# A change to a kernel

A Trainium2 kernel in raw Bass. Each change is traced through the code before it is run; then its result is given, and at the end why.

## The inputs

The reference program's inputs, by name, type and shape:

~~~text
x: float32 [3125, 256]
src: int32 [50000]
dst: int32 [50000]
edge_weight: float32 [50000]
L0_gnn_weight1: float32 [64, 256]
L0_gnn_weight2: float32 [64, 256]
L0_gnn_gamma: float32 [256]
L0_gnn_beta: float32 [256]
L0_ffn_W_gat: float32 [256, 16]
L0_ffn_att_src: float32 [4, 4]
L0_ffn_att_dst: float32 [4, 4]
L0_ffn_b_gat: float32 [16]
L0_ffn_ln_gamma: float32 [16]
L0_ffn_ln_beta: float32 [16]
L0_ffn_W1: float32 [4, 256, 512]
L0_ffn_b1: float32 [4, 512]
L0_ffn_W2: float32 [4, 512, 256]
L0_ffn_b2: float32 [4, 256]
L0_ffn_edge_index: int32 [2, 32768]
L1_gnn_W_qkv: float32 [256, 768]
L1_gnn_b_qkv: float32 [768]
L1_gnn_W_out: float32 [256, 256]
L1_gnn_b_out: float32 [256]
L1_ffn_gate_w: float32 [256, 16]
L1_ffn_gate_b: float32 [16]
L1_ffn_w1: float32 [16, 256, 512]
L1_ffn_b1: float32 [16, 512]
L1_ffn_w2: float32 [16, 512, 256]
L1_ffn_b2: float32 [16, 256]
L1_ffn_gamma: float32 [256]
L1_ffn_beta: float32 [256]
~~~

## The kernel

This version passes the check below. Parts that the changes do not touch are left out, as marked.

~~~python
from contextlib import ExitStack
import concourse.bass as bass
from concourse import mybir
F32 = mybir.dt.float32
BF16 = mybir.dt.bfloat16
I32 = mybir.dt.int32
F16 = mybir.dt.float16
ALU = mybir.AluOpType
ACT = mybir.ActivationFunctionType
AX = mybir.AxisListType.X
P = 128
N = 3125
# ... lines 13 to 31 left out
NI = 4 * IB
GI = 16
NGI = NI // GI
IU = 112
NU = 4 * IU
NGU = NU // GI
# ... lines 38 to 40 left out
KZ = 4
VR = 16
JS, CT, CB = 12, 2, 6
NBK = NGI - 2 * CT
# ... lines 45 to 49 left out
QT = 4
# ... lines 51 to 53 left out
class Count:
    def __init__(self, eng, sem):
        self.eng, self.sem, self.base, self.n, self.start = eng, sem, 0, 0, 0
    def inc(self, ins):
        ins.then_inc(self.sem, 1)
        self.n += 1
    def wait(self):
        if not (isinstance(self.base, int) and self.base + self.n == 0):
# ... lines 62 to 65 left out
    def at(self, i, per):
        if isinstance(i, int) and i == 0:
# ... lines 68 to 72 left out
def loop(eng, trips, body, first=0):
    body(first)
    if trips > first + 1:
        with eng.Fori(first + 1, trips) as i:
            body(i)
def zero(i):
    return isinstance(i, int) and i == 0
def row(tile, t):
    return tile[:, bass.ds(t, 1), :].rearrange("p a d -> p (a d)")
def table_rows(tab):
    return tab.rearrange("(t p) f -> p t f", p=P)
def kernel_body(nc, x, src, dst, edge_weight, g0_w1, g0_w2, g0_gamma, g0_beta, f0_wgat,
# ... lines 85 to 105 left out
        def sem(name):
            own_sems.append(nc.alloc_semaphore(name=name + tag))
            return own_sems[-1]
# ... lines 109 to 112 left out
    def hold(eng, sem, value):
        if isinstance(value, int):
            eng.wait_ge(sem, value)
        else:
            name = str(eng.engine)
            if name not in ticks:
                ticks[name] = top.enter_context(nc.semaphore("tick_" + name.split(".")[-1]))
            eng.wait_ge(sem, value)
            eng.sem_inc(ticks[name], 1)
    with top:
# ... lines 123 to 125 left out
        ones = keep_sb(top, "ones", [P, P])
# ... lines 127 to 142 left out
        def start_phase():
            ctx, sb, ps, sem = phase()
            with ctx:
# ... lines 146 to 148 left out
                with nc.Block() as block:
# ... lines 150 to 154 left out
                    def _(dve):
                        c = Count(dve, made)
                        c.inc(v.memset(X[:, NT - 1, :], 0.0))
                        c.inc(v.memset(ones[:, :], 1.0))
# ... lines 159 to 162 left out
                        for tile, op in ((ident, ALU.is_equal), (upper, ALU.is_ge), (below, ALU.is_lt)):
                            c.seq(v.tensor_scalar(tile[:, :], iota_free[:, :], iota_part[:, :], None, op))
        def items_phase(srcI, dlI, wI, tile_row, key_rows, nbrU, dlN, tile_u, goal_rows, zeros, XN, xn_table):
            ctx, sb, ps, sem = phase()
            with ctx:
# ... lines 168 to 201 left out
                with nc.Block() as block:
# ... lines 203 to 211 left out
                    def _(act):
                        def root(g):
                            act.wait_ge(stats, (g + 1) * GT)
                            a.activation(sd[:, group(g)], mv[:, group(g), 1], ACT.Sqrt, bias=eps_col[:, :]).then_inc(rooted, 1)
# ... lines 216 to 249 left out
                    def _(dve):
# ... lines 251 to 274 left out
                        c.inc(v.tensor_scalar(odds[:, :], ones[:, :], oddf[:, 0:1], None, ALU.mult))
# ... lines 276 to 302 left out
                        for k in range(4):
                            c.inc(v.tensor_scalar(pick[:, k, :], chunk_f[:, :], pc[:, k:k + 1], None, ALU.is_equal))
# ... lines 305 to 312 left out
                        c.inc(v.tensor_copy(srcI[:, :], psI[1][:, 0:NI]))
# ... lines 314 to 328 left out
                        for k in range(4):
                            c.inc(v.tensor_scalar(pick2[:, k, :], chunk_2[:, :], pc[:, k:k + 1], None, ALU.is_equal))
# ... lines 331 to 354 left out
                    def _(pe):
                        pe.wait_ge(below_t, 1)
                        nc.tensor.matmul(psS[:, NT:2 * NT - 1], odds[:, :], under_t[:, :], start=True, stop=True)
                        nc.tensor.matmul(psS[:, 0:NT - 1], ones[:, :], under_t[:, :], start=True, stop=True).then_inc(summed, 1)
                        pe.wait_ge(spread_s, 1)
                        for k in range(4):
                            ins = nc.tensor.matmul(psT[:, k * IB:(k + 1) * IB], ones[0:IB, :], spread[0:IB, k, :], start=True, stop=True)
# ... lines 362 to 372 left out
                        for k in range(4):
                            ins = nc.tensor.matmul(psU[:, k * IU:(k + 1) * IU], ones[0:IU, :], spread2[0:IU, k, :], start=True, stop=True)
# ... lines 375 to 384 left out
        def run_flags(dve, c, dstf, nextf, NJ, keep, pen, cont, tmp):
            c.seq(v.memset(keep[:, 0:1], 0.0))
            c.seq(v.tensor_tensor(keep[:, 1:NJ], dstf[:, 1:NJ], dstf[:, 0:NJ - 1], ALU.is_equal))
            c.seq(v.tensor_scalar(pen[:, :], keep[:, :], 1.0, BIG, ALU.subtract, ALU.mult))
            c.seq(v.tensor_tensor(tmp[:, 0:1], dstf[:, NJ - 1:NJ], nextf[:, :], ALU.is_equal))
# ... lines 390 to 473 left out
        def gnn0_phase(srcI, dlI, wI, tile_row, key_rows, XN, tile_u, goal_rows, H, gam, bet,
                       keyC, lo, hi, carried, first, endrow, none_row, firstrow, pay_out):
            ctx, sb, ps, sem = phase()
            with ctx:
# ... lines 478 to 481 left out
                kb, same = sb("kb", [P, 2, GI, P]), sb("same", [P, 2, GI, P])
                hot = sb("hot", [P, 2, GI, P])
                of_units = lambda t: t.rearrange("p s i e -> p (s i e)")[:, 0:NGU * PW].rearrange("p (g w) -> p g w", w=PW)
                wide, pens = of_units(kb[:, :, :, :]), of_units(same[:, :, :, :])
# ... lines 486 to 500 left out
                psB, psV, psR = ps("psB", [P, 2, QT, P]), ps("psV", [P, 2, 2, D]), ps("psR", [P, 512])
# ... lines 502 to 507 left out
                iotas, onesies, histed, splits, equals, looked, selected, spots, gathered, sorted_, cleared = (
                    sem(n) for n in ("iotas", "onesies", "histed", "splits", "equals", "looked", "selected", "spots", "gathered", "sorted", "cleared"))
                Bs, Vs = sb("Bs", [P, 2, QT, P]), sb("Vs", [P, VR, D])
# ... lines 511 to 516 stand in the diff
                added = [sem(f"added{k}") for k in range(NTAB)]
                ready, chain, built, ranked, weighed, b_done, b_out, expanded, rows_out, placed = (
                    sem(n) for n in ("ready", "chain", "built", "ranked", "weighed", "b_done", "b_out", "expanded", "rows_out", "placed"))
                minus = {(1, 0), (2, 0), (3, 0), (2, 1), (3, 2), (1, 3)}
# ... lines 521 to 526 stand in the diff
                        def keys(m, s, z):
                            at = bass.ds(m * GI + z * (GI // KZ), GI // KZ)
                            sp.dma_start(kb[:, s, z * (GI // KZ):(z + 1) * (GI // KZ), :].rearrange("p i e -> p (i e)"),
                                         key_rows[at, :].rearrange("i e -> (i e)").partition_broadcast(P)).then_inc(kb_in[s], 16)
                        for m in range(2):
                            for z in range(KZ):
                                keys(m, m, z)
                        def sort_keys(k, s):
                            sp.dma_start(keyB[:, s, :, :].rearrange("p j e -> p (j e)"),
                                         sort_tabs[0][bass.ds(k * JS * P, JS * P)].partition_broadcast(P)).then_inc(keyB_in[s], 16)
                        def sort_lows(k, s):
                            sp.dma_start(lowB[:, s, :, :].rearrange("p j e -> p (j e)"),
                                         sort_tabs[1][bass.ds(k * JS * P, JS * P)].partition_broadcast(P)).then_inc(lowB_in[s], 16)
# ... lines 540 to 546 left out
                                    sp.dma_start(Ht[64 * (ra % 2):64 * (ra % 2) + 64, ra // 2, 64 * cb:64 * cb + 64],
                                                 wd[:, 64 * comp:64 * comp + 64]).then_inc(h_in, 16)
                        sp.dma_start(gam[:, :], g0_gamma.rearrange("(m p) -> p m", p=P), allow_slow_non_contiguous=True).then_inc(h_in, 16)
                        sp.dma_start(bet[:, :], g0_beta.rearrange("(m p) -> p m", p=P), allow_slow_non_contiguous=True).then_inc(h_in, 16)
# ... lines 551 to 557 stand in the diff
                                if not isinstance(b, int):
                                    k = m - 2 * CT
                                    hold(sp, equals, k - 1)
                                    sort_keys(k, s)
                                    hold(sp, onesies, k)
                                    sort_lows(k + 1, 1 - s)
                        for b in range(1, CT + 1):
                            ahead(b)
                        sp.wait_ge(onesies, 1)
# ... lines 567 to 573 stand in the diff
                        sp.dma_start(pen_tab.rearrange("g p w -> p g w"), pens[:, :, :]).then_inc(pens_out, 16)
                        sp.wait_ge(gates_s, 1)
                        sp.dma_start(gate_tab, gates[:, :, :, :].rearrange("g n h i -> g (n h i)")).then_inc(pens_out, 16)
                        sp.wait_ge(pens_out, 32)
                    @block.vector
                    def _(dve):
                        c = Count(dve, chain)
                        c.inc(v.tensor_scalar(spare[:, :], iota_part[:, :], float(NP), None, ALU.add))
                        c.inc(v.memset(nil[:, :], 0.0))
                        c.seq(v.memset(halves[:, :], 0.5))
# ... lines 584 to 589 stand in the diff
                        c.inc(v.memset(zeroh[:, :], 0.0))
                        c.inc(v.memset(resets[:, :, 1:JS + 1], 1.0))
                        c.inc(v.memset(resets[:, :, 0:1], 0.0))
                        dve.wait_ge(iotas, 1)
                        c.seq(v.tensor_copy(iota_h[:, :], iota_i[:, :]))
                        dve.sem_inc(cleared, 1)
                        def build(k, s, nth):
                            cols = bass.ds(k * JS, JS)
                            hold(dve, lowB_in[s], 16 * nth)
                            v.tensor_scalar(lowT[:, s, :, :].rearrange("p j e -> p (j e)"), lowB[:, s, :, :].rearrange("p j e -> p (j e)"),
                                            iota_part[:, 0:1], None, ALU.is_equal)
                            v.tensor_tensor(onelo[:, s, :, :], iota_free[:, :].unsqueeze(1).broadcast_to([P, JS, P]),
                                            lo[:, cols].unsqueeze(2).broadcast_to([P, JS, P]), ALU.is_equal)
                            v.tensor_tensor(onehi[:, s, :, :], iota_free[:, 0:NH].unsqueeze(1).broadcast_to([P, JS, NH]),
                                            hi[:, cols].unsqueeze(2).broadcast_to([P, JS, NH]), ALU.is_equal).then_inc(onesies, 1)
                        def choose(k, s):
# ... lines 606 to 617 left out
                            if not isinstance(k, int) or k >= 2:
                                hold(dve, gathered, k - 1)
                            for u in range(JS):
                                v.tensor_scalar(hot_row[:, s, u, :], iota_h[:, 0:P], part[:, 0, u:u + 1], None, ALU.is_equal)
                                ins = v.tensor_scalar(hot_col[:, s, u, :], iota_h[:, :], part[:, 1, u:u + 1], carried[:, bass.ds(k * JS + u, 1)],
                                                      ALU.is_equal, ALU.mult)
                            ins.then_inc(spots, 1)
                        def count_on(i, s):
                            m = 2 * i + s
                            c.inc(v.tensor_copy(keyS[:, :], keyC[:, bass.ds(m * JS, JS)]))
# ... lines 628 to 636 left out
                            for u in range(JS):
                                ins = v.scalar_tensor_tensor(junk2[:, u, :], keyB[:, s, u, :], keyS[:, u:u + 1], below[:, :],
                                                             ALU.is_equal, ALU.mult, accum_out=posB[:, u:u + 1])
# ... lines 640 to 650 stand in the diff
                                if u % QT == QT - 1:
                                    ins.then_inc(weighed, 1)
                            hold(dve, ranked, m + 1)
                            c.seq(v.tensor_scalar(lead[:, :], psR[:, 0:GI], rise[:, 0:1], 2.5, ALU.mult, ALU.is_lt))
                            c.seq(v.tensor_tensor(spotf[:, :], off[:, cols], lead[:, :], ALU.mult))
# ... lines 656 to 659 left out
                        def tally(n, s):
                            cols = bass.ds(n * JS, JS)
                            if not isinstance(n, int) or n >= 2:
                                hold(dve, tallied, n - 1)
                            v.tensor_tensor(onelo[:, s, :, :], iota_free[:, :].unsqueeze(1).broadcast_to([P, JS, P]),
                                            lo[:, cols].unsqueeze(2).broadcast_to([P, JS, P]), ALU.is_equal)
                            v.tensor_tensor(onehi[:, s, :, :], iota_free[:, 0:NH].unsqueeze(1).broadcast_to([P, JS, NH]),
                                            hi[:, cols].unsqueeze(2).broadcast_to([P, JS, NH]), ALU.is_equal).then_inc(tallies, 1)
                        def run_starts():
# ... lines 669 to 673 left out
                            c.seq(v.tensor_tensor_scan(scan[:, :], ones[:, 0:NH], tot[:, :], 0.0, ALU.mult, ALU.add))
# ... lines 675 to 692 left out
                        loop(dve, CT, counting)
# ... lines 694 to 710 left out
                        loop(dve, TRIPS, placing, CT)
                        c.end(TRIPS - CT)
# ... lines 713 to 718 left out
                        dve.wait_ge(b_done, NGI * (GI // QT))
                        c.inc(v.memset(gates[:, :, :, :], -BIG))
                        c.inc(v.tensor_copy(start[:, :], tile_u[:, 0:NU:GI]))
                        c.seq(v.tensor_tensor(pens[:, :, 0:P + 1], wide[:, :, 1:P + 2], wide[:, :, 0:P + 1], ALU.is_equal))
# ... lines 723 to 740 left out
                    def _(pe):
                        pe.wait_ge(ready, 1)
# ... lines 743 to 755 left out
                        def look_up(k, s):
                            hold(pe, splits, k + 1)
                            if not isinstance(k, int) or k >= 1:
# ... lines 759 to 768 left out
                        def pairs(b, head, between):
                            def expand(q):
                                hold(pe, b_out, QB * b + q + 1)
                                for h in range(2):
                                    r = 2 * q + h
                                    if not zero(b) or r >= 2:
                                        hold(pe, rows_out, 2 * QB * b + r - 1)
                                    for x in range(2):
                                        u = 2 * r + x
                                        t = pe.value_load(tile_row[0:1, bass.ds(U * b + u, 1)], min_val=0, max_val=NT - 1)
                                        ins = nc.tensor.matmul(psV[:, r % 2, x, :], Bs[:, q % 2, 2 * h + x, :], XN[:, bass.ds(t, 1), :].rearrange("p a d -> p (a d)"),
                                                               start=True, stop=True)
                                    ins.then_inc(expanded, 1)
                            for s in range(2):
                                m = 2 * b + s
# ... lines 784 to 791 stand in the diff
                                    q = s * (GI // QT) + z
                                    hold(pe, weighed, QB * b + q + 1)
                                    if not zero(b) or q >= 2:
                                        hold(pe, b_out, QB * b + q - 1)
                                    for x in range(QT):
                                        u = z * QT + x
                                        ins = nc.tensor.matmul(psB[:, q % 2, x, :], hot[:, s, u, :], same[:, s, u, :], start=True, stop=True)
# ... lines 799 to 807 left out
                        loop(pe, CT, lambda b: pairs(b, lambda b, s: None, batches))
# ... lines 809 to 811 left out
                        nc.tensor.matmul(psL[:, P:P + NH], ones[:, :], counts[:, :], start=True, stop=True).then_inc(summed, 1)
# ... lines 813 to 821 left out
                        loop(pe, TRIPS, lambda b: pairs(b, earlier_blocks, this_block), CT)
                        pe.wait_ge(placed, NGI)
                        look_up(NBK - 1, 1)
                        collect(NBK - 2, 0)
                        pe.wait_ge(b_out, QB * TRIPS)
                        pe.wait_ge(ways_s, 1)
                        for n in range(2):
                            ins = nc.tensor.transpose(psB[0:NGU, 0, n, :], ways[:, n, :], ident[:, :])
                        ins.then_inc(ways_t, 1)
                        collect(NBK - 1, 1)
# ... lines 832 to 837 stand in the diff
                                    r = 2 * q + h
                                    hold(act, expanded, 2 * QB * b + r + 1)
                                    for x in range(2):
                                        u = 2 * r + x
                                        if not zero(b) or u >= VR:
                                            hold(act, added[u % NTAB], 16 * (b * (U // NTAB) + u // NTAB - VR // NTAB + 1))
                                    a.copy(Vs[:, 2 * r % VR:2 * r % VR + 2, :], psV[:, r % 2, :, :]).then_inc(rows_out, 1)
                            for q in range(QB):
                                hold(act, b_done, QB * b + q + 1)
# ... lines 847 to 856 stand in the diff
                        pool.wait_ge(blank, 16 * NTAB * ZP)
                        def body(b):
                            for s in range(2):
                                hold(pool, placed, 2 * b + s + 1)
                                for u in range(GI):
                                    j = s * GI + u
                                    k = j % NTAB
                                    hold(pool, rows_out, U // 2 * b + j // 2 + 1)
                                    if not zero(b) or j >= NTAB:
                                        hold(pool, added[k], 16 * (b * (U // NTAB) + j // NTAB))
                                    pool.indirect_dma_start(out=sum_tabs[k], out_offset=bass.IndirectOffsetOnAxis(ap=spot[:, s, u:u + 1], axis=0),
                                                            in_=Vs[:, j % VR, :], in_offset=None, compute_op=ALU.add).then_inc(added[k], 16)
                        loop(pool, TRIPS, body)
                        for k in range(NTAB):
                            pool.wait_ge(added[k], 16 * (NI // NTAB))
        def sorted_keys(block, sb, ps, sem, first, key_out, keep, pen, cont, src, lows_made):
# ... lines 873 to 888 left out
            def on_vector(dve):
# ... lines 890 to 893 left out
                c.inc(v.tensor_scalar(shift[:, :], iota_free[:, :], lowp[:, 0:1], None, ALU.is_equal))
# ... lines 895 to 899 left out
                c.inc(v.tensor_tensor(hot_row[:, :, :], iota_f[:, 0:P].unsqueeze(1).broadcast_to([P, NT, P]),
                                      part[:, 0, :].unsqueeze(2).broadcast_to([P, NT, P]), ALU.is_equal))
                c.inc(v.tensor_tensor(hot_col[:, :, :], iota_f[:, :].unsqueeze(1).broadcast_to([P, NT, T]),
                                      part[:, 1, :].unsqueeze(2).broadcast_to([P, NT, T]), ALU.is_equal))
# ... lines 904 to 917 left out
                c.seq(v.tensor_scalar(tmp[:, :], iota_part[:, :], float(P - 1), -2.0, ALU.is_equal, ALU.mult))
# ... lines 919 to 937 left out
        def gnn0_dense(H, gam, bet, first, key_out, keep, pen, cont, src, XNT, w_dram, PN, sink):
            ctx, sb, ps, sem = phase()
            with ctx:
# ... lines 941 to 960 left out
                with nc.Block() as block:
# ... lines 962 to 1103 left out
                    def _(act):
# ... lines 1105 to 1114 left out
                        def squash(g):
                            if g >= 2:
                                act.wait_ge(mm2, (g - 1) * GT)
                            for m in range(2):
                                ins = a.activation(tt[:, g % 2, m, :], O1T[:, m, g * GT * P:(g + 1) * GT * P], ACT.Tanh, bias=bia[:, m:m + 1], scale=scl[:, m:m + 1])
                            ins.then_inc(tanhs, 1)
                        def root(g):
                            act.wait_ge(stats, (g + 1) * GT)
                            a.activation(sd[:, group(g)], mv[:, group(g), 1], ACT.Sqrt, bias=eps_col[:, :]).then_inc(rooted, 1)
# ... lines 1124 to 1133 left out
                        a.activation(scl[:, :], col_mv[:, :, 1], ACT.Sqrt, bias=eps_col[:, :]).then_inc(col_sd, 1)
# ... lines 1135 to 1156 left out
        def gat_phase(HG, XNT, b1T, cont, endrow, G):
# ... lines 1158 to 1163 left out
            with ctx:
# ... lines 1165 to 1187 left out
                hidden, acted, rows_out, rows_read = (sem(n) for n in ("hidden", "acted", "rows_out", "rows_read"))
# ... lines 1189 to 1204 left out
                with nc.Block() as block:
                    @block.gpsimd
                    def _(pool):
                        pool.wait_ge(scored, 1)
                        pool.wait_ge(zeroed, 16)
                        for t in range(NT):
                            pool.indirect_dma_start(out=adst_tab, out_offset=bass.IndirectOffsetOnAxis(ap=first2[:, t:t + 1], axis=0),
                                                    in_=HG[:, t, H:2 * H], in_offset=None).then_inc(moved, 16)
                        pool.wait_ge(tabled, 16)
                        pool.indirect_dma_start(out=hd[:, :], out_offset=None, in_=h_tab,
                                                in_offset=bass.IndirectOffsetOnAxis(ap=dst2[:, 0:1], axis=0)).then_inc(first_in, 16)
                        for b in range(NG2 // GB):
                            if b >= GS:
                                pool.wait_ge(got[b % GS], 16 * GB * (b // GS))
                            for j in range(b * GB, (b + 1) * GB):
                                pool.indirect_dma_start(out=ST[:, j, :], out_offset=None, in_=h_tab,
                                                        in_offset=bass.IndirectOffsetOnAxis(ap=src2[:, j:j + 1], axis=0)).then_inc(got[b % GS], 16)
# ... lines 1222 to 1225 left out
                        for t in range(NT):
                            pool.indirect_dma_start(out=own[:, t, :], out_offset=None, in_=gat_tab,
                                                    in_offset=bass.IndirectOffsetOnAxis(ap=endrow[:, t:t + 1], axis=0)).then_inc(own_in, 16)
                    @block.vector
                    def _(dve):
# ... lines 1231 to 1238 left out
                        def one_hots(k):
# ... lines 1240 to 1243 left out
                            c.inc(v.tensor_tensor(hotH[:, k % 2, :, :], iota_free[:, 0:NT].unsqueeze(1).broadcast_to([P, LBN, NT]),
                                                  highf[:, NG2 + k * LBN:NG2 + (k + 1) * LBN].unsqueeze(2).broadcast_to([P, LBN, NT]), ALU.is_equal))
                            c.inc(v.tensor_scalar(hotL[:, k % 2, :, :], lowB[:, k % LSL, :, :], iota_part[:, 0:1], None, ALU.is_equal))
# ... lines 1247 to 1260 left out
                        c.seq(v.tensor_tensor(oh[:, :, :], iota_free[:, :].unsqueeze(1).broadcast_to([P, NT, P]),
                                              cm[:, :].unsqueeze(2).broadcast_to([P, NT, P]), ALU.is_equal))
# ... lines 1263 to 1314 left out
                        c.seq(v.tensor_scalar(eqm[:, :], bc(H), cont[:, :], None, ALU.is_equal))
# ... lines 1316 to 1387 left out
                        for n in range(2):
                            c.seq(v.tensor_reduce(m_[:, n, :], SC[:, :, :], AX, ALU.max))
                            c.seq(v.tensor_tensor(t1[:, :, :], SC[:, :, :], over(m_[:, n, :]), ALU.is_equal))
                            c.seq(v.scalar_tensor_tensor(t1[:, :, :], t1[:, :, :], -float(P), numbers, ALU.mult, ALU.add))
                            c.seq(v.tensor_reduce(first_[:, :], t1[:, :, :], AX, ALU.min))
                            c.seq(v.tensor_tensor(mask[n][:, :, :], t1[:, :, :], over(first_[:, :]), ALU.is_equal))
# ... lines 1394 to 1405 left out
                    def _(pe):
# ... lines 1407 to 1433 left out
                        def down(n):
                            e = n // NG
                            pe.wait_ge(acted, (n + 1) * FC0)
                            for t in range(GT):
# ... lines 1438 to 1442 left out
                                ins.then_inc(rows_out, 1)
                                look_up()
                        def spread_tails():
                            pe.wait_ge(weighed, NLU)
                            pe.wait_ge(diags, 1)
                            nc.tensor.matmul(psL[:, 0, 0:4 * P], ones[:, :], diag[:, 0:4, :].rearrange("p h c -> p (h c)"), start=True, stop=True)
                            nc.tensor.matmul(psL[:, 1, 0:P], ones[:, :], diag[:, H, :], start=True, stop=True).then_inc(spread, 1)
# ... lines 1450 to 1469 left out
                    def _(act):
                        def gelu(n):
                            if n >= 2:
                                act.wait_ge(rows_out, (n - 1) * GT)
                            for f in range(FC0):
                                act.wait_ge(hidden, n * FC0 + f + 1)
                                a.activation(hT[:, n % 2, f, :].rearrange("p (a c) -> p a c", a=2), psH[f % 2][:, :, 0:HN], ACT.Gelu,
                                             bias=b1T[:, n // NG * FC0 + f:n // NG * FC0 + f + 1]).then_inc(acted, 1)
# ... lines 1478 to 1481 left out
                        for n in range(STEPS):
# ... lines 1483 to 1489 left out
                            for t in range(GT):
                                act.wait_ge(rows_out, n * GT + t + 1)
# ... lines 1492 to 1501 left out
                        a.activation(var[:, :], var[:, :], ACT.Sqrt, bias=eps_col[:, :], scale=1.0 / F).then_inc(rooted, 1)
# ... lines 1503 to 1547 left out
        def add_experts_phase(G, table, w_dram, bias, kv, Qs, dlN):
            ctx, sb, ps, sem = phase()
            with ctx:
# ... lines 1551 to 1571 left out
                with nc.Block() as block:
                    @block.sync
                    def _(sp):
# ... lines 1575 to 1583 left out
                        sp.dma_start(bb[:, :], bias.partition_broadcast(P)).then_inc(w_in, 16)
# ... lines 1585 to 1602 left out
                    def _(dve):
# ... lines 1604 to 1624 left out
                        def evacuate(t):
# ... lines 1626 to 1629 left out
                            elif g == 1 and t == g * GT:
# ... lines 1631 to 1659 left out
                    def _(pe):
# ... lines 1661 to 1664 left out
                        def turn_rows(g):
                            for t in tiles(g):
# ... lines 1667 to 1669 left out
                                elif t == 0:
# ... lines 1671 to 1707 left out
                    def _(act):
# ... lines 1709 to 1714 left out
                        def root(g):
                            act.wait_ge(stats, (g + 1) * GT)
                            a.activation(sd[:, group(g)], mv[:, group(g), 1], ACT.Sqrt, bias=eps_col[:, :]).then_inc(rooted, 1)
# ... lines 1718 to 1737 left out
        def gate_phase(SC, E, G, chosen=None, weight=None):
            ctx, sb, ps, sem = phase()
            with ctx:
# ... lines 1741 to 1744 left out
                with nc.Block() as block:
                    @block.vector
                    def _(dve):
# ... lines 1748 to 1750 left out
                        for n in range(2):
                            c.seq(v.tensor_reduce(m[:, n, :], SC[:, :, :], AX, ALU.max))
                            c.seq(v.tensor_tensor(t1[:, :, :], SC[:, :, :], over(m[:, n, :]), ALU.is_equal))
                            c.seq(v.scalar_tensor_tensor(t1[:, :, :], t1[:, :, :], -float(P), numbers, ALU.mult, ALU.add))
                            c.seq(v.tensor_reduce(first[:, :], t1[:, :, :], AX, ALU.min))
                            c.seq(v.tensor_tensor(mask[n][:, :, :], t1[:, :, :], over(first[:, :]), ALU.is_equal))
# ... lines 1757 to 1781 left out
        def dispatch_phase(chosen, token_of, place_of, block_expert, b1T, room, W2r):
# ... lines 1783 to 1785 left out
            with ctx:
# ... lines 1787 to 1807 left out
                with nc.Block() as block:
# ... lines 1809 to 1818 left out
                    def _(pe):
                        pe.wait_ge(marked, 1)
                        nc.tensor.matmul(psTot[:, 0:E * NT], ones[:, :], flat(both[:, :, :]), start=True, stop=True)
# ... lines 1822 to 1831 left out
                    def _(dve):
# ... lines 1833 to 1869 left out
                        for g in range(NG):
# ... lines 1871 to 1874 left out
                            c.inc(v.tensor_tensor(hot_row[:, g % 2, :, :], iota_free[:, :].unsqueeze(1).broadcast_to([P, HB, P]), wide(side(0), P), ALU.is_equal))
                            c.seq(v.tensor_tensor(hot_col[:, g % 2, :, :], iota_free[:, 0:KB].unsqueeze(1).broadcast_to([P, HB, KB]), wide(side(1), KB), ALU.is_equal))
# ... lines 1877 to 1889 left out
        def sparse_experts_phase(block_expert, token_of, place_of, W1r, W2r, b1T, room):
# ... lines 1891 to 1893 left out
            with ctx:
# ... lines 1895 to 1905 left out
                turned, columns, w1_copied, hidden, acted, rows_out, rows_read = (
                    sem(n) for n in ("turned", "columns", "w1_copied", "hidden", "acted", "rows_out", "rows_read"))
                def after(eng, sem_, value):
                    if not isinstance(value, int) or value > 0:
                        hold(eng, sem_, value)
                def there(k):
                    return not isinstance(k, int) or k < KB
                with nc.Block() as block:
                    @block.gpsimd
                    def _(pool):
                        def gather(k):
                            pool.indirect_dma_start(out=xb[:, k % S, :], out_offset=None, in_=xn_tab,
                                                    in_offset=bass.IndirectOffsetOnAxis(ap=token_of[:, k:k + 1], axis=0)).then_inc(x_in[k % S], 16)
                        for k in range(S):
                            gather(k)
                        for k in range(KB):
# ... lines 1922 to 1925 left out
                            pool.indirect_dma_start(out=y_tab, out_offset=bass.IndirectOffsetOnAxis(ap=place_of[:, k:k + 1], axis=0),
# ... lines 1927 to 1934 left out
                    def _(pe):
# ... lines 1936 to 1949 left out
                        def down(k, s):
                            e = pe.value_load(block_expert[0:1, bass.ds(k, 1)], min_val=0, max_val=E3 - 1)
                            hold(pe, acted, k + 1)
                            after(pe, rows_read, k - 1)
                            for f in range(FC3):
                                ins = nc.tensor.matmul(psY[:, s % 2, 0:D], hT[:, s % 2, f, :], W2r[:, f, bass.ds(e, 1), :].rearrange("p a d -> p (a d)"),
                                                       start=(f == 0), stop=(f == FC3 - 1))
                            ins.then_inc(rows_out, 1)
# ... lines 1958 to 1961 left out
                        def body(i):
                            for s in range(S):
                                k = S * i + s
                                if there(k + 1):
                                    up(k + 1, (s + 1) % S)
                                if there(k + 2):
                                    turn(k + 2, (s + 2) % S, i if s + 2 < S else i + 1)
                                down(k, s)
                        loop(pe, PASSES - 1, body)
                        body(PASSES - 1)
                    @block.scalar
                    def _(act):
                        def relu(k, s):
                            e = act.value_load(block_expert[0:1, bass.ds(k, 1)], min_val=0, max_val=E3 - 1)
                            hold(act, hidden, k + 1)
                            after(act, rows_out, k - 1)
                            for f in range(FC3):
                                ins = a.activation(hT[:, s % 2, f, :], psH[:, s % 2, f * P:(f + 1) * P], ACT.Relu, bias=b1T[:, bass.ds(e * FC3 + f, 1)])
                            ins.then_inc(acted, 1)
                        relu(0, 0)
                        def body(i):
                            for s in range(S):
                                if there(S * i + s + 1):
                                    relu(S * i + s + 1, (s + 1) % S)
                        loop(act, PASSES - 1, body)
                        body(PASSES - 1)
                    @block.vector
                    def _(dve):
                        def first_weights(k, s):
                            e = dve.value_load(block_expert[0:1, bass.ds(k, 1)], min_val=0, max_val=E3 - 1)
                            after(dve, hidden, k - 1)
                            v.tensor_copy(w1c[:, s % 2, :, :], W1r[:, :, bass.ds(e, 1), :].rearrange("p c a f -> p c (a f)")).then_inc(w1_copied, 1)
# ... lines 1994 to 2007 left out
                        def body(i):
                            for s in range(S):
                                k = S * i + s
                                if there(k + 2):
                                    first_weights(k + 2, (s + 2) % S)
                                    spread(k + 2, (s + 2) % S)
                                e = dve.value_load(block_expert[0:1, bass.ds(k, 1)], min_val=0, max_val=E3 - 1)
                                hold(dve, rows_out, k + 1)
                                if not zero(i):
                                    hold(dve, y_out[s], 16 * i)
                                v.tensor_tensor(yb[:, s, :], psY[:, s % 2, 0:D], b2s[:, bass.ds(e, 1), :].rearrange("p a d -> p (a d)"), ALU.add).then_inc(rows_read, 1)
                        loop(dve, PASSES - 1, body)
                        body(PASSES - 1)
        def combine_phase(weight):
            ctx, sb, ps, sem = phase()
            with ctx:
# ... lines 2024 to 2033 left out
                with nc.Block() as block:
# ... lines 2035 to 2054 left out
                    def _(dve):
# ... lines 2056 to 2071 left out
                        def scale(g):
# ... lines 2073 to 2084 left out
                        for g in range(NG):
                            if g + 1 < NG:
                                mix(g + 1)
                            scale(g)
# ... lines 2089 to 2092 left out
                    def _(act):
                        for g in range(NG):
                            act.wait_ge(stats, (g + 1) * GT)
                            a.activation(sd[:, group(g)], mv[:, group(g), 1], ACT.Sqrt, bias=eps_col[:, :]).then_inc(rooted, 1)
                            act.wait_ge(offset, g + 1)
                            for t in tiles(g):
                                a.activation(Y[:, t, :], Y[:, t, :], ACT.Identity, bias=back[:, t:t + 1], scale=rs[:, t:t + 1]).then_inc(normed, 1)
        def attention_phase(nbrU, dlN, tile_u, Qs, acc):
# ... lines 2101 to 2104 left out
            HP, RING, LAG = GI // QU, 2 * GI // QU, 5
            TRIPS = NGU // 2
            AW = H * C1
            ctx, sb, ps, sem = phase()
            with ctx:
# ... lines 2110 to 2124 left out
                staged, chain, squared, hots, evac, expanded, q_read, scored = (
                    sem(n) for n in ("staged", "chain", "squared", "hots", "evac", "expanded", "q_read", "scored"))
# ... lines 2127 to 2130 left out
                def began(b, off):
                    return not isinstance(b, int) or RING * b + off >= 0
                def later(n, least):
                    return not isinstance(n, int) or n >= least
                with nc.Block() as block:
                    @block.gpsimd
                    def _(pool):
                        def body(b):
                            for s in range(2):
                                if not zero(b):
                                    hold(pool, weighed, RING * (b - 1) + HP * s + 1)
                                nc.gpsimd.tensor_copy(iS[:, s, :], nbrU[:, bass.ds((2 * b + s) * GI, GI)]).then_inc(staged, 1)
                                hold(pool, staged, 2 * b + s + 1)
                                for j in range(HP):
                                    k = HP * s + j
                                    if j and not zero(b):
                                        hold(pool, weighed, RING * (b - 1) + k + 1)
                                    q = RING * b + k
                                    if zero(b) and k >= 3:
                                        pool.wait_ge(q_read, k - 2)
                                    for u in range(QU * j, QU * j + QU):
                                        if not zero(b) and u % QU == 2:
                                            hold(pool, q_read, q - 1)
                                        pool.indirect_dma_start(out=KV[:, s, u, :], out_offset=None, in_=kv_tab,
                                                                in_offset=bass.IndirectOffsetOnAxis(ap=iS[:, s, u:u + 1], axis=0)).then_inc(kv_in[k], 16)
                        loop(pool, TRIPS, body)
                    @block.sync
                    def _(sp):
                        def lows(g, s):
                            sp.dma_start(lowB[:, s, :, :].rearrange("p j e -> p (j e)"), low_tab[bass.ds(g * GI * P, GI * P)].partition_broadcast(P)).then_inc(low_in[s], 16)
                        for s in range(2):
                            lows(s, s)
                        def body(b):
                            for s in range(2):
                                g = 2 * b + s
                                if not zero(b):
                                    hold(sp, args, 2 * (g - 1))
                                    hold(sp, starred, 2 * (g - 2) + 1)
                                sp.dma_start(pen[:, s, :], pen_tab[bass.ds(g, 1), :, :].rearrange("a p w -> p (a w)")).then_inc(pen_in[s], 16)
                                sp.dma_start(gate[:, s, :, :, :].rearrange("p n h i -> p (n h i)"), gate_tab[bass.ds(g, 1), :]).then_inc(pen_in[s], 16)
                                hold(sp, evac, HP * (g + 1))
                                lows(g + 2, s)
                        loop(sp, TRIPS, body)
                        for s in range(2):
                            sp.wait_ge(low_in[s], 16 * (TRIPS + 1))
                    @block.vector
                    def _(dve):
# ... lines 2178 to 2225 left out
                        def tiles_of(b, k):
                            q = RING * b + k - LAG - 1
                            return [dve.value_load(tile_u[0:1, bass.ds(QU * q + 2 * x, 1)], min_val=0, max_val=NT - 1) for x in range(2)]
                        def regroup(b, k, t):
# ... lines 2230 to 2232 left out
                            else:
# ... lines 2234 to 2237 left out
                                tile = acc[:, bass.ds(t, 1), :].rearrange("p a (h c) -> p (a h) c", h=H)
# ... lines 2239 to 2282 left out
                        def body(b):
                            c.at(b, PER)
                            for k in range(RING):
                                step(b, k)
                            if c.n < PER:
                                dve.sem_inc(chain, PER - c.n)
                                c.n = PER
                        loop(dve, TRIPS, body)
                        c.end(TRIPS)
                        for k in range(LAG + 1):
                            step(TRIPS, k, False)
# ... lines 2294 to 2299 left out
                    def _(pe):
                        def expand(b, k):
# ... lines 2302 to 2305 left out
                            for x in range(QU):
                                if x % 2 == 0:
                                    t = pe.value_load(tile_u[0:1, bass.ds(QU * q + x, 1)], min_val=0, max_val=NT - 1)
                                ins = nc.tensor.matmul(psQ[:, (k + 1) % 2, x * D:(x + 1) * D], hotT[:, (k + 1) % 2, x * P:(x + 1) * P],
                                                       Qs[:, bass.ds(t, 1), :].rearrange("p a d -> p (a d)"), start=True, stop=True)
# ... lines 2311 to 2323 left out
                        def step(b, k, new=True):
# ... lines 2325 to 2344 left out
                            if past and j == 0:
                                hold(pe, carried, 2 * g)
                                for n in range(2):
                                    ins = nc.tensor.matmul(psM[:, 3 * P + n:3 * P + n + 1], turned[0:1, n, :, :].rearrange("p i h -> p (i h)"), ones[0:1, 0:1],
# ... lines 2349 to 2351 left out
                        def body(b):
                            for k in range(RING):
                                step(b, k)
# ... lines 2355 to 2358 left out
                    def _(act):
                        def one_hots(b, k):
                            n, at = RING * b + k + 1, (k + 1) % RING * QU
                            slot, nth = (k + 1) // HP % 2, (n // RING if isinstance(n, int) else b + (k + 1) // RING) + 1
# ... lines 2363 to 2365 left out
                            a.activation(awayT[:, :], lowB[:, slot, (k + 1) % HP, :], ACT.Square, bias=iota_part[:, 0:1]).then_inc(squared, 1)
# ... lines 2367 to 2370 left out
                            for x in range(QU):
                                a.activation(away[:, x, :], iota_free[:, :], ACT.Square, bias=dlN[:, bass.ds(QU * n + x, 1)]).then_inc(squared, 1)
# ... lines 2373 to 2375 left out
                            a.activation(hotT[:, (k + 1) % 2, :], awayT[:, :], ACT.Relu, bias=ones[:, 0:1], scale=-1.0).then_inc(evac, 1)
                            hold(act, squared, (QU + 1) * (n + 1))
                            a.activation(hot[:, at:at + QU, :], away[:, :, :], ACT.Relu, bias=ones[:, 0:1], scale=-1.0).then_inc(hots, 1)
                        def cut_node(b, k):
                            o = 1 - k // HP
                            hold(act, pen_in[o], 32 * (b if o else b + 1))
                            a.activation(star[:, 1, :], iota_free[0:H, :], ACT.Square, bias=pen[0:H, o, PW - 1:PW]).then_inc(starred, 1)
                            hold(act, starred, 2 * (2 * b + k // HP) - 1)
                            a.activation(star[:, 0, :], star[:, 1, :], ACT.Relu, bias=ones[0:H, 0:1], scale=-1.0).then_inc(starred, 1)
# ... lines 2385 to 2402 left out
                        def exponents(b, k):
# ... lines 2404 to 2406 left out
                            a.activation(fac[:, :], fac[:, :], ACT.Exp, scale=SCALE).then_inc(fac_out, 1)
# ... lines 2408 to 2442 left out
                        def body(b):
                            for k in range(RING):
                                step(b, k)
# ... lines 2446 to 2448 left out
        def finish_phase(agg, SC, W1r, W2r):
# ... lines 2450 to 2452 left out
            with ctx:
# ... lines 2454 to 2468 left out
                with nc.Block() as block:
# ... lines 2470 to 2582 left out
                    def _(act):
# ... lines 2584 to 2598 left out
                        def root(g):
                            act.wait_ge(stats, (g + 1) * GT)
                            a.activation(sd[:, group(g)], mv[:, group(g), 1], ACT.Sqrt, bias=eps_col[:, :]).then_inc(rooted, 1)
# ... lines 2602 to 2614 left out
        with i_ctx:
# ... lines 2616 to 2620 left out
            with f_ctx:
# ... lines 2622 to 2629 left out
                with h_ctx:
# ... lines 2631 to 2634 left out
                    with g_ctx:
                        srcI, dlI, wI = (keep_sb(g_ctx, n, [P, NI]) for n in ("srcI", "dlI", "wI"))
# ... lines 2637 to 2694 left out
~~~

## The check

Each version is built for the chip and then run in the instruction-level simulator with its race detector on. The run must end, and the outputs must be finite and agree with the reference within bounds. A version can fail by a data race, a semaphore race, a deadlock, NaN or inf, wrong values, a read of memory that it has not written, or a refusal by the build. The simulator fills memory that was never written with NaN and refuses most reads of bytes that still belong to an earlier tile.

## Change 1, to the kernel above

~~~diff
--- before.py
+++ after.py
@@ -511,6 +511,7 @@
                 fall, rise, spare = sb("fall", [P, 1]), sb("rise", [P, 1]), sb("spare", [P, 1])
                 powers, halves, nil = sb("powers", [P, P]), sb("halves", [P, P]), sb("nil", [P, P])
                 off = sb("off", [P, NI])
+                squared = sem("squared")
                 lead, spotf = sb("lead", [P, GI]), sb("spotf", [P, GI])
                 spot = sb("spot", [P, 2, GI], I32)
                 kb_in = [sem("kb_in0"), sem("kb_in1")]
@@ -521,6 +522,7 @@
                 TRIPS = NGI // 2
                 U = 2 * GI
                 QB = U // QT
+                QG = GI // QT
                 with nc.Block() as block:
                     @block.sync
                     def _(sp):
@@ -551,7 +553,7 @@
                         def ahead(b):
                             for s in range(2):
                                 m = 2 * b + s
-                                hold(sp, built, m - 1)
+                                hold(sp, built, QG * (m - 1))
                                 for z in range(KZ):
                                     hold(sp, rows_out, GI // 2 * (m - 2) + GI // 2 // KZ * z + 1)
                                     keys(m, s, z)
@@ -567,7 +569,7 @@
                         sort_lows(2, 0)
                         with sp.Fori(CT + 1, TRIPS) as b:
                             ahead(b)
-                        sp.wait_ge(built, NGI)
+                        sp.wait_ge(built, QG * NGI)
                         for i in range(GI):
                             sp.dma_start(wide[8 * i:8 * i + 8, :, :], bass.AP(goal_rows.tensor, i * P, ((0, 8), (GI * P, NGU), (1, P + 2)))).then_inc(wide_in, 16)
                         sp.wait_ge(pens_s, 1)
@@ -584,6 +586,7 @@
                         c.seq(v.tensor_tensor_scan(powers[:, :], halves[:, :], nil[:, :], 2.0 ** 64, ALU.mult, ALU.add))
                         c.inc(v.tensor_tensor(halves[:, :], powers[:, :], ident[:, :], ALU.mult))
                         c.seq(v.tensor_scalar(off[:, :], srcI[:, :], spare[:, 0:1], None, ALU.subtract))
+                        c.inc(v.tensor_scalar(srcI[:, :], srcI[:, :], -1.0, None, ALU.mult))
                         c.seq(v.tensor_reduce(fall[:, :], halves[:, :], AX, ALU.add))
                         c.seq(v.reciprocal(rise[:, :], fall[:, :]))
                         dve.sem_inc(ready, 1)
@@ -640,11 +643,9 @@
                             ins.then_inc(equals, 1)
                         def pairs(b, s):
                             m = 2 * b + s
-                            hold(dve, kb_in[s], 16 * KZ * (b + 1))
                             if not zero(b):
                                 hold(dve, b_done, (m - 1) * (GI // QT))
                             cols = bass.ds(m * GI, GI)
-                            v.tensor_tensor(same[:, s, :, :], kb[:, s, :, :], srcI[:, cols].unsqueeze(2).broadcast_to([P, GI, P]), ALU.is_equal).then_inc(built, 1)
                             for u in range(GI):
                                 at = bass.ds(m * GI + u, 1)
                                 ins = v.tensor_scalar(hot[:, s, u, :], iota_free[:, :], dlI[:, at], wI[:, at], ALU.is_equal, ALU.mult)
@@ -784,8 +785,9 @@
                                 if s or not zero(b):
                                     hold(pe, placed, m)
                                 head(b, s)
-                                hold(pe, built, m + 1)
                                 for u in range(GI):
+                                    if u % QT == 0:
+                                        hold(pe, built, QG * m + u // QT + 1)
                                     ins = nc.tensor.matmul(psR[:, u:u + 1], same[:, s, u, :], fall[:, :], start=True, stop=True)
                                 ins.then_inc(ranked, 1)
                                 for z in range(GI // QT):
@@ -832,6 +834,13 @@
                         nc.tensor.matmul(psP[:, 0:T], zeroh[:, 0:P], zeroh[:, :], start=False, stop=True).then_inc(sorted_, 1)
                     @block.scalar
                     def _(act):
+                        def equals_of(m, s, nth, z):
+                            hold(act, kb_in[s], 16 * KZ * nth)
+                            for u in range(QT * z, QT * (z + 1)):
+                                a.activation(same[:, s, u, :], kb[:, s, u, :], ACT.Square, bias=srcI[:, bass.ds(m * GI + u, 1)]).then_inc(squared, 1)
+                            part_ = same[:, s, QT * z:QT * (z + 1), :]
+                            hold(act, squared, QT * (QG * m + z + 1))
+                            a.activation(part_, part_, ACT.Relu, bias=ones[:, 0:1], scale=-1.0).then_inc(built, 1)
                         def body(b):
                             def rows(q):
                                 for h in range(2):
@@ -847,10 +856,18 @@
                                 if not zero(b) or q >= 2:
                                     hold(act, expanded, 2 * (QB * b + q - 1))
                                 a.copy(Bs[:, q % 2, :, :], psB[:, q % 2, :, :]).then_inc(b_out, 1)
+                                if q < QG:
+                                    equals_of(2 * b + 1, 1, b + 1, q)
+                                elif not isinstance(b, int) or b < TRIPS - 1:
+                                    equals_of(2 * b + 2, 0, b + 2, q - QG)
                                 if q:
                                     rows(q - 1)
                             rows(QB - 1)
-                        loop(act, TRIPS, body)
+                        act.wait_ge(ready, 1)
+                        for z in range(QG):
+                            equals_of(0, 0, 1, z)
+                        loop(act, TRIPS - 1, body)
+                        body(TRIPS - 1)
                     @block.gpsimd
                     def _(pool):
                         nc.gpsimd.iota(iota_i[:, :], pattern=[[1, T]], base=0, channel_multiplier=0).then_inc(iotas, 1)
~~~

### Trace

1. Hunks in order.
 - 511: new semaphore `squared`.
 - 521: `QG = GI // QT` = 16 // 4 = 4.
 - 551: the sync queue's wait in `ahead` becomes `built >= QG * (m - 1)`; it guards `kb`.
 - 567: the final wait becomes `built >= QG * NGI`, before `wide` (a view of `kb`) is filled.
 - 584: `srcI` is negated in place on vector, after `off` is computed.
 - 640: vector drops its `kb_in[s]` wait and its write of `same`.
 - 784: PE waits on `built` every four columns.
 - 832: scalar gains `equals_of`, which reads `kb` and `srcI`, writes `same`, waits on `kb_in` and `squared`, and increments `squared` and `built`.
 - 847: scalar calls `equals_of` inside the `q` loop, adds a prologue, and peels the last trip.

2. `srcI` negation. Could scalar read `srcI` before it is negated? `c.seq` must wait after its instruction: `powers` comes from a `c.seq` scan and the next line reads it. The negation is a `c.inc`, and two `c.seq` lines (`fall`, `rise`) follow it before `dve.sem_inc(ready, 1)`. Scalar does `act.wait_ge(ready, 1)` first. The `off` line that reads the positive `srcI` is itself a `c.seq`, so it has finished. Closed for the printed readers; any reader in omitted lines cannot be judged.

3. Arithmetic. Square gives (kb − src)², and Relu with `scale=-1.0` and bias `ones` gives max(0, 1 − d²). For whole-number keys that is 1 on equality and 0 otherwise, as `is_equal` gave. The operands are SBUF tiles with [P, 1] biases, which ScalarE accepts according to the Trainium skill's ScalarE page. Legal.

4. The count on `squared`. Each `equals_of` call adds 4, and the wait is `QT * (QG * m + z + 1)`. For m=0, z=0 it is 4; for m=1, z=0 it is 20, after 16 from tile 0 plus 4. Tiles run in order 0, 1, 2, ..., so the counts agree. The in-place Relu therefore follows its Squares by a semaphore, and `built` rises once per group, 4 per tile.

5. Reuse of `same`. Does a write of slot 0 for tile 2 meet PE's reads for tile 0? In trip 0 at q=4, `hold(act, b_done, QB * b + q + 1)` is `b_done >= 5`, past tile 0's four groups; its rank matmuls stand ahead of those on PE. For tile 2b+1 at q=0, `b_done >= 8b+1` passes tile 2b−1's last group. Ordered.

6. Reuse of `kb`. For tile m, `built >= 4(m-1)` means tiles 0 to m−2 are finished, including m−2 in the same slot. The Relu that increments `built` waited for the Squares that read `kb`. The end wait `4 * NGI` covers all tiles. Ordered.

7. PE waits. For m=0, u=0, 4, 8, 12 need `built` 1, 2, 3, 4, matching the prologue's four calls. For m=1, u=0 needs 5, supplied by trip 0's q=0 call. Tile 0 needs no scalar call beyond the prologue. The counts agree.

8. Can scalar always obtain the keys it waits for? `equals_of` begins with `hold(act, kb_in[s], 16 * KZ * nth)`, so even z=0 needs all four key DMAs of the tile. The producer `ahead` runs, per z, `hold(sp, rows_out, GI // 2 * (m - 2) + GI // 2 // KZ * z + 1)`. With the numbers this is 8(m−2) + 2z + 1. `rows_out` is incremented by scalar's own `rows`: one copy for each of two `h`, so 2 for each `rows(q)` call and 16 per trip.

9. Odd tile, trip b, q=0: m=2b+1 needs at most 8(2b−1)+7 = 16b−1. All 16b increments of earlier trips precede that point. For b=0, keys of tile 1 come from the `range(2)` preload. Closed.

10. Even tile, trip 0, by hand. Scalar's order at each q is `a.copy(Bs...)`, then `equals_of`, then `if q: rows(q - 1)`.
 - q=0: `equals_of(1, 1, 1, 0)`; no rows. `rows_out` = 0.
 - q=1: group 1 of tile 1, then `rows(0)`; 2.
 - q=2: group 2, then `rows(1)`; 4.
 - q=3: group 3, then `rows(2)`; 6.
 - q=4: copy, then `equals_of(2, 0, 2, 0)`, which waits `kb_in[0] >= 16 * 4 * 2` = 128.

 The preload of tile 0 gives 64. The remaining 64 come from `ahead(1)`, s=0, m=2: its four waits are `rows_out >= 1, 3, 5, 7`. Three pass at 6, so `kb_in[0]` reaches 64 + 48 = 112. The fourth DMA waits for 7.

11. Can anything else raise `rows_out` to 7? In this phase the printed increment is only the one on `a.copy(Vs...)`. The next one is in `rows(3)`, which stands after the blocked `equals_of` on the same scalar stream. Could another DMA fill `kb_in[0]`? Only `keys` increments it, and tile 4 on that slot comes later in the sync queue than the stuck tile 2. ScalarE is a strict FIFO, so `rows(3)` cannot overtake. Both sides wait for ever.

12. The same happens in a general trip: m=2b+2, z=3 needs 16b+7, while scalar has issued 16b+6 at q=4. The last trip skips the call through `b < TRIPS - 1`, but trip 0 already stops. In the old code vector waited on `kb_in`, and scalar could go on to `rows(3)`; moving that wait onto scalar closes the cycle.

13. Weighing. Steps 2 to 7 show no ordering or operand fault on the printed lines. Step 10 is certain on every schedule and comes in the first trip: scalar waits for `kb_in[0] >= 128`, sync waits for `rows_out >= 7`, and that needs scalar. The forecast is a deadlock.

Verdict before the run: it deadlocks (chance of passing: 3 in 100).

### Result

The version deadlocked.

~~~text
DeadlockException: Deadlock detected!
simulate(): machine quiescent with 20 timeline(s) still parked — deadlock:
  core 0 I-2506: parked on SemWait { wait: SyncWait { sync_type: semaphore, id: 145, ant_name: Some("rows_out_5"), wait_mode: sem_ge_imm, wait_value: Some(7), wait_reg: None }, receive_overhead_ns: 12 }
  core 0 I-5499: parked on SemWait { wait: SyncWait { sync_type: semaphore, id: 131, ant_name: Some("kb_in0_5"), wait_mode: sem_ge_imm, wait_value: Some(128), wait_reg: None }, receive_overhead_ns: 8 }
  core 0 I-6312: parked on SemWait { wait: SyncWait { sync_type: semaphore, id: 145, ant_name: Some("rows_out_5"), wait_mode: sem_ge_imm, wait_value: Some(7), wait_reg: None }, receive_overhead_ns: 8 }
  core 0 I-688: parked on SemWait { wait: SyncWait { sync_type: semaphore, id: 145, ant_name: Some("rows_out_5"), wait_mode: sem_ge_imm, wait_value: Some(7), wait_reg: None }, receive_overhead_ns: 0 }
  core 0 I-982: parked on SemWait { wait: SyncWait { sync_type: semaphore, id: 111, ant_name: Some("tallied_5"), wait_mode: sem_ge_imm, wait_value: Some(7), wait_reg: None }, receive_overhead_ns: 7 }
[cut]
~~~

## Trying a fix

Step 10 of the trace found this fault: scalar is parked on `kb_in0_5` at 128, while a wait on `rows_out_5` for 7 is sync's fourth key wait of tile 2. A repair must let `rows(3)` run before the first even-tile `equals_of`; odd-tile calls can stay.

~~~diff
--- before.py
+++ after.py
@@ -859,8 +859,8 @@
                                 if q < QG:
                                     equals_of(2 * b + 1, 1, b + 1, q)
-                                elif not isinstance(b, int) or b < TRIPS - 1:
-                                    equals_of(2 * b + 2, 0, b + 2, q - QG)
                                 if q:
                                     rows(q - 1)
+                                if q >= QG and (not isinstance(b, int) or b < TRIPS - 1):
+                                    equals_of(2 * b + 2, 0, b + 2, q - QG)
                             rows(QB - 1)
                         act.wait_ge(ready, 1)
~~~

At `q == 4`, `rows(3)` now brings `rows_out` to 16b+8 before scalar waits for tile 2b+2's keys, which need 16b+7. No count or buffer size changes, and the writes of `same` still follow the `b_done` wait. `rows(3)` needs PE to finish `expand(3)`, which needs no part of tile 2b+2. The remaining risks are a left-out reader of `srcI`, now negative, and left-out waits in later trips; both look small. Chance of passing: 85 in 100.

The patched version passed the check.

The pass confirms the reorder and its count at `q == 4`; the patched version was not run on a chip. It cures the cycle, giving up only that even-tile calls stand ahead of `rows(q - 1)`. "must let `rows(3)` run before" is too strong: a smaller step than `GI // 2 // KZ * z` in sync's hold is another place. That `expand(3)` finishes in time rests partly on left-out PE lines.

## Why change 1 failed

The rule comes from the code: a stream may not wait for something that needs an increment issued later on that same stream. Before the change the wait on `kb_in[s]` stood on vector, so scalar stayed free to issue `rows(3)`. A chip would hang too: the Trainium skill's hang page names unsatisfiable semaphore waits as a cause, and ScalarE's queue is strict FIFO. Not run on a chip.

The trace in hindsight. The forecast was right. Step 10 decided it, and step 11 showed that no other printed increment helps. The result confirms the 128 and the 7. Step 2 left readers of `srcI` in omitted lines open; the patched version leaves the negation alone and passed, which closes the doubt for the check. The deadlocked run stops before slot 0 of `same` is written again, so it does not test step 5, and of step 6 it reaches only the first three key DMAs of tile 2; the patched version ran through both kinds of reuse without a race.

To carry over. When a wait moves to another engine's stream, follow what feeds it back to its source and check that no needed increment is issued later on that same stream; count it at the first trip and in a general one.
